# A change to a kernel

A Trainium2 kernel in raw Bass. Each change is traced through the code before it is run; then its result is given, and at the end why.

## The inputs

From the reference program:

~~~python
kernel_name = 'mk_perceiver_d1_seqx_r8_3fe034'
~~~

The reference program's inputs, by name, type and shape:

~~~text
x: float32 [128, 32, 128]
ctx_1024: float32 [128, 257, 128]
mask_BxS_bf1: bool [128, 32]
L0_xattn_attn_norm_w: float32 [2, 128]
L0_xattn_Wq: float32 [2, 128, 1024]
L0_xattn_Wk: float32 [2, 128, 1024]
L0_xattn_Wv: float32 [2, 128, 1024]
L0_xattn_Wo: float32 [2, 1024, 128]
L0_xattn_bo: float32 [2, 128]
L0_xattn_cross_norm_w: float32 [2, 128]
L0_xattn_cWq: float32 [2, 128, 1024]
L0_xattn_cWk: float32 [2, 128, 1024]
L0_xattn_cWv: float32 [2, 128, 1024]
L0_xattn_cWo: float32 [2, 1024, 128]
L0_xattn_cbo: float32 [2, 128]
L0_xattn_ff_norm_w: float32 [2, 128]
L0_xattn_ff_w1: float32 [2, 128, 512]
L0_xattn_ff_b1: float32 [2, 512]
L0_xattn_ff_w2: float32 [2, 512, 128]
L0_xattn_ff_b2: float32 [2, 128]
L0_xattn_norm_out_w: float32 [128]
L0_xattn_proj_w: float32 [128, 128]
L0_xattn_proj_b: float32 [128]
L0_attn_Wq: float32 [128, 128]
L0_attn_Wk: float32 [128, 128]
L0_attn_Wv: float32 [128, 128]
L0_attn_Wo: float32 [128, 128]
L0_ffn_wq: float32 [128, 128]
L0_ffn_bq: float32 [128]
L0_ffn_wk: float32 [128, 128]
L0_ffn_bk: float32 [128]
L0_ffn_wv: float32 [128, 128]
L0_ffn_bv: float32 [128]
L0_ffn_wo: float32 [128, 128]
L0_ffn_bo: float32 [128]
L0_ffn_ln1_g: float32 [128]
L0_ffn_ln1_b: float32 [128]
L0_ffn_ln2_g: float32 [128]
L0_ffn_ln2_b: float32 [128]
L0_ffn_wr: float32 [128, 8]
L0_ffn_w1: float32 [8, 128, 512]
L0_ffn_b1: float32 [8, 512]
L0_ffn_w2: float32 [8, 512, 128]
L0_ffn_b2: float32 [8, 128]
~~~

## The kernel

This version passes the check below. Parts that the changes do not touch are left out, as marked.

~~~python
from contextlib import ExitStack, contextmanager
import numpy as np
import concourse.bass as bass
from concourse import mybir
F32 = mybir.dt.float32
U8 = mybir.dt.uint8
ALU = mybir.AluOpType
ACT = mybir.ActivationFunctionType
AX = mybir.AxisListType
P = 128
B, S, D = 128, 32, 128
BT = P // S
NT = B // BT
LAYERS = 2
NH, DH, ROT = 16, 64, 32
NG = 4
HG = NH // NG
SK = 257
# ... lines 19 to 30 left out
def in_pairs(eng, count, tile):
    with eng.Fori(0, count // 2 - 1) as u:
        tile(2 * u, 0, False)
# ... lines 34 to 39 stand in the diff
    def go(self, ins):
        self.n += 1
        ins.then_inc(self.sem, 1)
    def __call__(self, ins):
        self.go(ins)
        self.eng.wait_ge(self.sem, self.base + self.n)
class Core:
    def __init__(self, nc, dram, stack):
        self.nc, self.dram, self.stack = nc, dram, stack
        self.PS = stack.enter_context(nc.psum_tensor("PS", [P, 8, 512], F32))
        self.X = self.buffer(stack, "X", [P, NT, D])
        self.ident = self.buffer(stack, "ident", [P, P])
# ... lines 52 to 54 left out
        self.rstd = self.buffer(stack, "rstd", [P, NT, 1])
        self.x_tiles = dram["x"].rearrange("(t b) s d -> (b s) t d", b=BT)
    def sem(self, name):
        self.sems.append(self.nc.alloc_semaphore(name=name))
# ... lines 59 to 74 left out
        self.core = core
# ... lines 76 to 107 left out
def build(nc, dram):
    with ExitStack() as top:
        core = Core(nc, dram, top)
# ... lines 111 to 122 left out
        HB = core.buffer(top, "HB", [P, NT, D])
# ... lines 124 to 136 left out
def normalise(core, dst, src, name):
    nc, done = core.nc, core.sem(name)
# ... lines 139 to 145 left out
def heads(width, g):
    per = P // width
    first = g % per + 4 * per * (g // per)
    return range(first, first + 4 * per, per)
def perceiver(core, st):
    nc, dram = core.nc, core.dram
    def buf(name, shape, dt=F32):
        return core.buffer(st, name, shape, dt)
# ... lines 154 to 156 left out
    W = {n: buf("w_" + n, [P, NH * ROT]) for n in ("sqR", "skR", "sqN", "skN", "cqR", "ckR")}
# ... lines 158 to 233 left out
class Rope:
    def __init__(self, nc, step, raw, keep, cos, sin, out, swap):
        self.nc, self.step, self.raw, self.keep, self.cos, self.sin, self.out, self.swap = (
            nc, step, raw, keep, cos, sin, out, swap)
    def first(self):
        self.step.go(self.nc.vector.tensor_tensor(self.keep, self.raw, self.cos, ALU.mult))
        self.step(self.nc.vector.stream_shuffle(self.raw, self.raw, self.swap))
    def second(self):
        self.step(self.nc.vector.tensor_tensor(self.raw, self.raw, self.sin, ALU.mult))
        return self.nc.vector.tensor_tensor(self.out, self.raw, self.keep, ALU.add)
# ... lines 244 to 268 stand in the diff
            SCj = SC.rearrange("p (m j) -> p m j", j=S)
            flat = lambda a: a[:].rearrange("p g n -> p (g n)")
            def per_row(v):
                return v[:].unsqueeze(2).to_broadcast([P, NG * BT, S])
            with nc.Block() as block:
                @block.gpsimd
                def _(pool):
                    nc.gpsimd.memset(QD[:], 0.0).then_inc(s["zeroed"], 1)
                    with pool.Fori(0, NT) as n:
                        pool.wait_ge(s["k_turned"], 2 * n + 2)
                        nc.gpsimd.tensor_copy(allow[:, 0, :], mask_bytes[:, n, :]).then_inc(s["pool_steps"], 1)
                        pool.wait_ge(s["pool_steps"], n + 1)
                        pool.sem_inc(s["held"], 1)
                        nc.gpsimd.tensor_scalar(forbid[:], allow[:], -1.0, BIG, ALU.add,
# ... lines 283 to 291 stand in the diff
                            dve.wait_ge(s["rot_ready"], 2 * n + k + 1)
                            if k == 1:
                                dve.wait_ge(s["q_turned"], n + 1)
                            bc = lambda a: tables[a][:, 0:S].unsqueeze(1).to_broadcast([P, NG * BT, S])
                            rope = Rope(nc, step, view(PS[:, k, :]), view(keep[:]), bc(c), bc(i), view(flat(QR)),
                                        SWAP_HALVES)
                            rope.first()
                            if k == 0:
                                rope.second().then_inc(s["q_turned"], 1)
                                continue
                            step(nc.vector.tensor_tensor(rope.raw, rope.raw, rope.sin, ALU.mult))
                            for pair in range(2):
                                r = slice(64 * pair, 64 * pair + 64)
                                nc.vector.tensor_tensor(K[r, :, pair, :],
# ... lines 306 to 347 stand in the diff
                            nc.scalar.activation(K[r, :, pair, :], PS[r, 3, :].rearrange("p (g n) -> p g n", g=NG),
                                                 ACT.Copy).then_inc(s["k_plain_kept"], 1)
                    def rotated(n):
                        act.wait_ge(s["q_turned"], n + 1)
                        for h in range(HG):
# ... lines 353 to 398 stand in the diff
                                        PS[64 * pair:64 * pair + 64, 4, g * P + b * S:g * P + (b + 1) * S],
# ... lines 400 to 429 stand in the diff
        names = ("h_ready", "hT_ready", "hT_kept", "rot_ready", "q_turned", "q_rot_spread", "q_plain_ready",
                 "q_plain_kept", "ctxT_ready", "ctxT_kept", "last_kept", "k_ready", "k_turned", "scores_ready",
                 "top_ready", "exp_done", "inverse_ready", "pT_ready", "pT_kept", "u_ready", "last_part_ready",
                 "u_normed", "uT_ready", "uT_kept", "out_ready", "x_added", "dve_steps", "zeroed", "held")
        self.sems = {n: core.sem("cross_" + n) for n in names}
        self.sems["ctx_loaded"] = [core.sem(f"cross_ctx_loaded{b}") for b in range(BT)]
    def run(self, W, VO, QK, norm_row, bias_row, tables, last_rows_T):
        core, nc, PS, X, s = self.core, self.core.nc, self.core.PS, self.core.X, self.sems
        NS = BT * NG
        NK = 2 * BT
        KEEP_Q, KEEP_K, ADD = 3, 3, 1
        TILE_STEPS = NK * KEEP_K + KEEP_Q + ADD
        ctx = core.dram["ctx"]
        with ExitStack() as st:
            def buf(name, shape):
                return core.buffer(st, "cross_" + name, shape)
            H, HT = buf("H", [P, D]), buf("HT", [P, P])
# ... lines 447 to 454 left out
            PR = [buf(f"PR{i}", [P, SK]) for i in range(4)]
            PT = [buf(f"PT{i}", [P, 2, P]) for i in range(2)]
            last_part = [buf(f"last_part{i}", [P, D]) for i in range(2)]
            U = [buf(f"U{i}", [P, D]) for i in range(2)]
            UT = buf("UT", [P, NH, BT, S])
            minus_top, total, inverse = buf("minus_top", [P, NS]), buf("total", [P, NS]), buf("inverse", [P, NS])
            def pair(src):
                return tables[src][:].unsqueeze(1).to_broadcast([P, 2, SK])
# ... lines 463 to 474 stand in the diff
                    def load(t, b):
                        row = BT * t + b
                        sp.dma_start(C[b][:], ctx[row, 0:2 * P, :].rearrange("(c p) d -> p c d", p=P))\
# ... lines 478 to 482 left out
                    with sp.Fori(0, NT - 1) as t:
                        for b in range(BT):
                            sp.wait_ge(s["u_normed"], t * NS + NG * (b + 1))
                            load(t + 1, b)
                @block.gpsimd
                def _(pool):
# ... lines 489 to 495 left out
                    def tile(n, parity, first, last):
                        for q in range(NS):
# ... lines 498 to 502 left out
                            pool.wait_ge(s["inverse_ready"], NS * n + q + 1)
                            wait(pool, "u_normed", NS * n + q - 1)
                            pool.sem_inc(s["held"], 1)
                            nc.gpsimd.tensor_scalar(last_part[q % 2][:], last_bc[b][:], PR[q % 4][:, SK - 1:SK],
                                                    inverse[:, q:q + 1], ALU.mult, ALU.mult)\
# ... lines 508 to 514 stand in the diff
                        nc.vector.scalar_tensor_tensor(H[:], X[:, n, :], core.rstd[:, n, :], norm_row[:],
                                                       ALU.mult, ALU.mult).then_inc(s["h_ready"], 1)
                    def key_rope(step, b, half):
                        return Rope(nc, step, PS[:, 0:2, 0:SK], keep[:], pair("cos_k"), pair("sin_k"),
                                    KR[b % 2][:, 2 * half:2 * half + 2, :], SWAP_HALVES)
                    def keys_first(step, n, b, half):
                        dve.wait_ge(s["k_ready"], NK * n + 2 * b + half + 1)
                        wait(dve, "k_turned", NK * n + 2 * b + half)
                        key_rope(step, b, half).first()
                    def keys_second(step, n, b, half):
                        key_rope(step, b, half).second().then_inc(s["k_turned"], 1)
# ... lines 526 to 530 left out
                    def add_out(step, n):
                        dve.wait_ge(s["out_ready"], n + 1)
                        nc.vector.tensor_tensor(X[:, n, :], X[:, n, :], PS[:, 6, 0:D], ALU.add)\
                          .then_inc(s["x_added"], 1)
                        dve.wait_ge(s["x_added"], n + 1)
                        step.go(nc.vector.tensor_tensor(X[:, n, :], X[:, n, :], bias_row[:], ALU.add))
                    def tile(n, parity, first, last):
                        step = Steps(dve, s["dve_steps"], 2 * KEEP_K + KEEP_Q + n * TILE_STEPS - (0 if first else ADD))
                        for q in range(NS + 2 * last):
                            b, g = divmod(q, NG)
                            if q < NS:
# ... lines 542 to 549 stand in the diff
                                nc.vector.reciprocal(inverse[:, r:r + 1], total[:, r:r + 1])\
                                  .then_inc(s["inverse_ready"], 1)
                            if q >= 2 or not first:
                                r = (q - 2) % NS
                                dve.wait_ge(s["u_ready"], NS * n + q - 1)
                                dve.wait_ge(s["last_part_ready"], NS * n + q - 1)
                                dve.wait_ge(s["inverse_ready"], NS * n + q - 1)
                                wait(dve, "uT_ready", NS * n + q - 3)
# ... lines 558 to 563 stand in the diff
                                add_out(step, n - 1)
                            if q == 8 and not last:
                                dve.wait_ge(s["rot_ready"], n + 2)
                                query_rope(step, 6).first()
                            if q == 9 and not last:
                                query_rope(step, 6).second().then_inc(s["q_turned"], 1)
                        assert step.n == TILE_STEPS - ADD * first - (2 * KEEP_K + KEEP_Q) * last
                    step = Steps(dve, s["dve_steps"], 0)
                    hidden(0)
                    keys_first(step, 0, 0, 0)
                    keys_second(step, 0, 0, 0)
                    dve.wait_ge(s["rot_ready"], 1)
                    query_rope(step, 5).first()
# ... lines 577 to 583 stand in the diff
                    def keep_ctxT(n, b):
                        act.wait_ge(s["ctxT_ready"], BT * n + b + 1)
                        nc.scalar.activation(ctxT[:, b % BT, 0:2 * P], PS[:, 6, 0:2 * P],
                                             ACT.Copy).then_inc(s["ctxT_kept"], 1)
                    def keep_hT(n, bank):
                        act.wait_ge(s["hT_ready"], n + 1)
                        nc.scalar.activation(HT[:], PS[:, bank, 0:P], ACT.Copy).then_inc(s["hT_kept"], 1)
# ... lines 591 to 595 left out
                    def spread(n, parity, h):
                        act.wait_ge(s["q_turned"], n + 1)
# ... lines 598 to 600 left out
                    def tile(n, parity, first, last):
                        for q in range(NS + 3 * last):
                            b, g = divmod(q, NG)
                            if q < NS:
                                act.wait_ge(s["top_ready"], NS * n + q + 1)
                                wait(act, "pT_ready", NS * n + q - 3)
                                wait(act, "last_part_ready", NS * n + q - 3)
                                nc.scalar.activation(PR[q % 4][:], PS[:, 2 + q % 2, 0:SK], ACT.Exp,
                                                     bias=minus_top[:, q:q + 1],
                                                     accum_out=total[:, q:q + 1]).then_inc(s["exp_done"], 1)
                            if (1 <= q or not first) and q <= NS:
                                act.wait_ge(s["pT_ready"], NS * n + q)
                                wait(act, "u_ready", NS * n + q - 2)
                                nc.scalar.activation(PT[(q - 1) % 2][:].rearrange("p c n -> p (c n)"),
                                                     PS[:, 4, 0:2 * P], ACT.Copy).then_inc(s["pT_kept"], 1)
                            if q >= 3 or not first:
                                act.wait_ge(s["uT_ready"], NS * n + q - 2)
# ... lines 618 to 632 left out
                    keep_hT(0, 7)
                    for g in range(NG):
                        keep_plain(0, 0, g, (2, 3, 4, 7)[g])
# ... lines 636 to 642 stand in the diff
                        pe.wait_ge(s["ctx_loaded"][b % BT], 32 * (n + b // BT) + 32)
                        for c in range(2):
                            ins = nc.tensor.transpose(PS[:, 6, c * P:(c + 1) * P], C[b % BT][:, c, :], core.ident[:])
                        ins.then_inc(s["ctxT_ready"], 1)
                    def keys(n, b, half):
                        pe.wait_ge(s["ctxT_kept"], BT * n + b + 1)
                        pe.wait_ge(s["last_kept"], BT * n + b + 1)
                        wait(pe, "k_turned", NK * n + 2 * b + half)
                        for i in range(2):
                            g = 2 * half + i
                            ins = nc.tensor.matmul(PS[:, i, 0:SK], W["ckR"][:, g * P:(g + 1) * P],
                                                   ctxT[:, b % BT, :], start=True, stop=True)
                        ins.then_inc(s["k_ready"], 1)
                    def turn_h(n, bank):
                        pe.wait_ge(s["h_ready"], n + 1)
                        nc.tensor.transpose(PS[:, bank, 0:P], H[:], core.ident[:]).then_inc(s["hT_ready"], 1)
                    def rotary_queries(bank):
# ... lines 660 to 662 left out
                        ins.then_inc(s["rot_ready"], 1)
                    def plain_queries(g, bank):
                        for h in range(HG):
                            ins = nc.tensor.matmul(PS[:, bank, h * P:(h + 1) * P], QK[:, g * HG + h, :], HT[:],
                                                   start=True, stop=True)
                        ins.then_inc(s["q_plain_ready"], 1)
                    def out_tile(n):
                        pe.wait_ge(s["uT_kept"], NS * n + NS)
                        for h in range(NH):
                            ins = nc.tensor.matmul(PS[:, 6, 0:D], UT[:, h].rearrange("p b i -> p (b i)"),
                                                   VO[:, h, :], start=(h == 0), stop=(h == NH - 1))
                        ins.then_inc(s["out_ready"], 1)
                    def bank6(n, q, last):
# ... lines 676 to 684 stand in the diff
                            turn_h(n + 1, 6)
                        if q == 6:
                            if last:
                                pe.wait_ge(s["x_added"], n)
                            else:
                                pe.wait_ge(s["hT_kept"], n + 2)
# ... lines 691 to 693 left out
                        if q == 7:
                            pe.wait_ge(s["ctxT_kept"], BT * n + 4)
                            rotary_queries(6)
                        if q == 10:
                            pe.wait_ge(s["q_turned"], n + 2)
# ... lines 699 to 702 left out
                        if q in PLAIN_AT:
                            g = PLAIN_AT.index(q)
                            if g in (0, 3):
                                pe.wait_ge(s["ctxT_kept"], BT * n + (5 if g == 0 else 6))
# ... lines 707 to 709 left out
                    def tile(n, parity, first, last):
                        for q in range(NS + 3 * last):
                            b, g = divmod(q, NG)
                            if q < NS:
# ... lines 714 to 719 left out
                                if g % 2 == 0:
                                    pe.wait_ge(s["k_turned"], NK * n + 2 * b + g // 2 + 1)
                                wait(pe, "exp_done", NS * n + q - 1)
                                out = PS[:, 2 + q % 2, 0:SK]
                                nc.tensor.matmul(out, QN[parity][:, g, b].rearrange("p h i -> p (h i)"),
                                                 ctxT[:, b, :], start=True, stop=False)
# ... lines 726 to 734 stand in the diff
                                for c in range(2):
                                    ins = nc.tensor.transpose(PS[:, 4, c * P:(c + 1) * P],
                                                              PR[(q - 1) % 4][:, c * P:(c + 1) * P], core.ident[:])
                                ins.then_inc(s["pT_ready"], 1)
                            if (2 <= q or not first) and q <= NS + 1:
                                pe.wait_ge(s["pT_kept"], NS * n + q - 1)
                                wait(pe, "u_normed", NS * n + q - 2)
                                for c in range(2):
                                    ins = nc.tensor.matmul(PS[:, 5, 0:D], PT[q % 2][:, c, :],
# ... lines 744 to 754 stand in the diff
                    keys(0, 0, 0)
                    pe.wait_ge(s["hT_kept"], 1)
                    rotary_queries(5)
                    for g in range(NG):
# ... lines 759 to 765 stand in the diff
    def __init__(self, core):
        self.core = core
        names = ("h_ready", "hT_ready", "hT_kept", "hidden_ready", "gelu_done", "out_ready", "added", "done")
        self.sems = {n: core.sem("ffn_" + n) for n in names}
    def run(self, W1, W2, b1, norm_row, bias_row):
        core, nc, PS, s = self.core, self.core.nc, self.core.PS, self.sems
# ... lines 772 to 774 left out
        with ExitStack() as st:
            H = core.buffer(st, "ffn_H", [P, 4, D])
            HT = core.buffer(st, "ffn_HT", [P, 4 * P])
            G = [core.buffer(st, f"ffn_G{i}", [P, FC, 4 * P]) for i in range(2)]
            with nc.Block() as block:
                @block.vector
                def _(dve):
                    def front(n):
                        for j in range(4):
                            nc.vector.scalar_tensor_tensor(H[:, j, :], X4[:, n, j, :], R4[:, n, j, :], norm_row[:],
                                                           ALU.mult, ALU.mult).then_inc(s["h_ready"], 1)
                        dve.wait_ge(s["hT_ready"], n + 1)
                        nc.vector.tensor_copy(HT[:], PS[:, 0, :]).then_inc(s["hT_kept"], 1)
                    def tile(n, parity, last):
                        if not last:
                            front(n + 1)
                        dve.wait_ge(s["out_ready"], n + 1)
                        nc.vector.tensor_tensor(X4[:, n], X4[:, n], PS[:, 5, :].rearrange("p (j d) -> p j d", j=4),
                                                ALU.add).then_inc(s["added"], 1)
                        dve.wait_ge(s["added"], n + 1)
                        nc.vector.tensor_tensor(X4[:, n], X4[:, n], bias_row[:].unsqueeze(1).to_broadcast([P, 4, D]),
                                                ALU.add).then_inc(s["done"], 1)
# ... lines 797 to 801 left out
                    def tile(n, parity, last):
                        for c in range(FC):
                            act.wait_ge(s["hidden_ready"], FC * n + c + 1)
                            nc.scalar.activation(G[parity][:, c, :], PS[:, 1 + c, :], ACT.Gelu,
                                                 bias=b1[:, c:c + 1]).then_inc(s["gelu_done"], 1)
                    in_pairs(act, NU, tile)
                @block.tensor
                def _(pe):
                    def front(n, first):
                        pe.wait_ge(s["h_ready"], 4 * n + 4)
                        for j in range(4):
                            ins = nc.tensor.transpose(PS[:, 0, j * P:(j + 1) * P], H[:, j, :], core.ident[:])
                        ins.then_inc(s["hT_ready"], 1)
                        pe.wait_ge(s["hT_kept"], n + 1)
                        for c in range(FC):
                            if not first:
                                pe.wait_ge(s["gelu_done"], FC * (n - 1) + c + 1)
                            nc.tensor.matmul(PS[:, 1 + c, :], W1[:, c * P:(c + 1) * P], HT[:],
                                             start=True, stop=True).then_inc(s["hidden_ready"], 1)
                    def tile(n, parity, last):
                        if not last:
                            front(n + 1, False)
                        else:
                            pe.wait_ge(s["added"], n)
                        pe.wait_ge(s["gelu_done"], FC * n + FC)
                        for j in range(4):
                            for c in range(FC):
                                ins = nc.tensor.matmul(PS[:, 5, j * D:(j + 1) * D],
                                                       G[parity][:, c, j * P:(j + 1) * P],
                                                       W2[:, c, :], start=(c == 0), stop=(c == FC - 1))
                        ins.then_inc(s["out_ready"], 1)
                    front(0, True)
                    in_pairs(pe, NU, tile)
def project(core, st, HB):
    nc, PS, dram = core.nc, core.PS, core.dram
# ... lines 837 to 841 left out
    loaded, h_ready, hT_ready, hT_kept, out_ready, added, done = (
        core.sem("proj_" + n) for n in ("loaded", "h_ready", "hT_ready", "hT_kept", "out_ready", "added", "done"))
    H = core.buffer(st, "proj_H", [P, 4, D])
    HT = core.buffer(st, "proj_HT", [P, 4 * P])
    Wp = core.buffer(st, "proj_W", [P, D])
    norm_row, bias_row = core.buffer(st, "proj_norm", [P, D]), core.buffer(st, "proj_bias", [P, D])
# ... lines 848 to 887 left out
class SmallAttention:
    def __init__(self, core, st):
        self.core = core
        buf = lambda name, shape: core.buffer(st, "small_" + name, shape)
# ... lines 892 to 896 left out
        self.H, self.HT = buf("H", [P, D]), buf("HT", [P, P])
# ... lines 898 to 900 left out
        self.PR, self.PT = buf("PR", [P, NG, P]), buf("PT", [P, NG, P])
        self.picked, self.OT = buf("picked", [P, BT, HG, S]), buf("OT", [P, BT, S])
    def run(self, X, rotary):
        core, nc, PS, dram = self.core, self.core.nc, self.core.PS, self.core.dram
# ... lines 905 to 909 left out
        W, rows, tables, H, HT = self.W, self.rows, self.tables, self.H, self.HT
# ... lines 911 to 917 left out
        SC = PS[:, 0:4, 0:P].rearrange("p g (b j) -> p g b j", j=S)
        FRONT_STEPS, BACK_STEPS = (7, 5) if rotary else (3, 6)
        def per_row(v):
            return v[:].unsqueeze(3).to_broadcast([P, NG, BT, S])
        def all_tiles(eng, tile):
            with eng.Fori(0, NT - 1) as n:
                tile(n, False)
            tile(NT - 1, True)
        with nc.Block() as block:
# ... lines 927 to 931 left out
            def _(dve):
                def hidden(step, n):
                    norm = nc.vector.tensor_scalar(H[:], X[:, n, :], core.mean_var[:, n, 0:1], core.rstd[:, n, :],
                                                   ALU.subtract, ALU.mult)
                    if rotary:
                        norm.then_inc(h_ready, 1)
                    else:
                        step(norm)
                        step(nc.vector.tensor_tensor(H[:], H[:], rows["g"][:], ALU.mult))
                        nc.vector.tensor_tensor(H[:], H[:], rows["b"][:], ALU.add).then_inc(h_ready, 1)
                def queries_keys(step, n):
                    view = lambda a: a.rearrange("p (b i) -> p b i", i=S)
                    dve.wait_ge(qkv_ready, n + 1)
                    for k, out in enumerate((self.Q, self.K)):
                        raw = PS[:, 6, k * P:(k + 1) * P]
                        if rotary:
# ... lines 948 to 952 left out
                            done = rope.second()
                        else:
                            done = nc.vector.tensor_scalar(out[:], raw, self.cols[:, k:k + 1],
# ... lines 956 to 1003 left out
            def _(act):
                def keep_hT(n):
                    act.wait_ge(hT_ready, n + 1)
                    nc.scalar.activation(HT[:], PS[:, 4, 0:P], ACT.Copy).then_inc(hT_kept, 1)
                def tile(n, last):
                    if not last:
                        keep_hT(n + 1)
                    act.wait_ge(shifted, n + 1)
                    nc.scalar.activation(SC, SC, ACT.Exp).then_inc(exp_done, 1)
                    act.wait_ge(pT_ready, n + 1)
                    nc.scalar.activation(self.PT[:].rearrange("p g n -> p (g n)"), PS[:, 5, :],
                                         ACT.Copy).then_inc(pT_kept, 1)
# ... lines 1016 to 1018 left out
            def _(pe):
                def front(n):
                    pe.wait_ge(h_ready, n + 1)
                    nc.tensor.transpose(PS[:, 4, 0:P], H[:], core.ident[:]).then_inc(hT_ready, 1)
                    pe.wait_ge(hT_kept, n + 1)
                    nc.tensor.matmul(PS[:, 6, 0:P], W["q"][:], HT[:], start=True, stop=True)
                    nc.tensor.matmul(PS[:, 6, P:2 * P], W["k"][:], HT[:], start=True, stop=True)
                    nc.tensor.matmul(PS[:, 6, 2 * P:3 * P], HT[:], W["v"][:], start=True,
                                     stop=True).then_inc(qkv_ready, 1)
# ... lines 1028 to 1059 left out
def experts(core, st, HB):
    nc, PS, dram, X = core.nc, core.PS, core.dram, core.X
    buf = lambda name, shape: core.buffer(st, "moe_" + name, shape)
# ... lines 1063 to 1069 left out
    H, HT = buf("H", [P, 4, D]), buf("HT", [P, 4 * P])
# ... lines 1071 to 1132 left out
    with nc.Block() as block:
# ... lines 1134 to 1145 left out
            nc.vector.tensor_tensor(E[:], L[:], each(row), ALU.subtract).then_inc(S_("shifted"), 1)
# ... lines 1147 to 1192 left out
        def _(pe):
            pe.wait_ge(S_("masks_ready"), 1)
            for k, m in enumerate((M1, M2)):
                flat = m[:].rearrange("p t e -> p (t e)")
# ... lines 1197 to 1346 left out
def kernel(**inputs):
# ... lines 1348 to 1352 left out
    dram = {n: nc.dram_tensor("in_" + n, a.shape, mybir.dt.from_np(a.dtype), kind="ExternalInput").ap()
            for n, a in arrays.items()}
    dram["out"] = nc.dram_tensor("out", (B, S, D), F32, kind="ExternalOutput").ap()
# ... lines 1356 to 1358 left out
~~~

## The check

Each version is built for the chip and then run in the instruction-level simulator with its race detector on. The run must end, and the outputs must be finite and agree with the reference within bounds. A version can fail by a data race, a semaphore race, a deadlock, NaN or inf, wrong values, a read of memory that it has not written, or a refusal by the build. The simulator fills memory that was never written with NaN and refuses most reads of bytes that still belong to an earlier tile. The race detector takes semaphore waits and drains, with what follows from them, as order. Queue order serves between TensorE's matmuls and transposes, except in the row-tile case below; on another engine it does not order a compute instruction's write after an earlier compute instruction's read, whatever the distance. It also counts as data races, when nothing orders them, two engines on one PSUM bank and 32-partition quadrant, reads included; two matmuls from different row tiles of one tiling mode into one bank and quadrant; and two Pool instructions in which different Q7 cores both read or both write the same 16 partitions, the cores being counted from each operand's start partition. A wait on an engine's compute instruction covers its earlier compute instructions. Most reads of SBUF or PSUM bytes last written under another tensor's name are refused, padding included.

## Change 1, to the kernel above

~~~diff
--- before.py
+++ after.py
@@ -34,6 +34,12 @@
         tile(2 * u + 1, 1, False)
     tile(count - 2, 0, False)
     tile(count - 1, 1, True)
+def in_slots(eng, slot):
+    slot(0, 0, True, False)
+    with eng.Fori(0, NT // 2 - 1) as u:
+        slot(2 * u + 1, 1, False, False)
+        slot(2 * u + 2, 0, False, False)
+    slot(NT - 1, 1, False, True)
 class Steps:
     def __init__(self, eng, sem, base):
         self.eng, self.sem, self.base, self.n = eng, sem, base, 0
@@ -244,25 +250,26 @@
 class SelfAttention:
     def __init__(self, core):
         self.core = core
-        names = ("h_ready", "hT_ready", "hT_kept", "rot_ready", "plain_ready", "q_turned", "k_turned",
+        names = ("h_ready", "hv_ready", "x_added", "hT_ready", "hT_kept", "rot_ready", "plain_ready", "q_turned", "k_turned",
                  "q_rot_spread", "q_plain_spread", "k_plain_kept", "mask_ready", "scores_ready", "shifted",
                  "exp_done", "probs_ready", "pT_ready", "pT_kept", "uT_ready", "uT_kept", "out_ready", "dve_steps",
                  "pool_steps", "zeroed", "held")
         self.sems = {n: core.sem("self_" + n) for n in names}
     def run(self, W, VO, norm_row, bias_row, tables, mask_bytes):
         core, nc, PS, X, s = self.core, self.core.nc, self.core.PS, self.core.X, self.sems
-        FRONT_STEPS, BACK_STEPS = 6, 7
+        ROPE, SOFTMAX, ADD = 6, 5, 1
         with ExitStack() as st:
             def buf(name, shape):
                 return core.buffer(st, "self_" + name, shape)
-            H = [buf(f"H{i}", [P, D]) for i in range(2)]
+            H, HV = buf("H", [P, D]), buf("HV", [P, D])
             HT = buf("HT", [P, P])
             keep = buf("keep", [P, NG * P])
             QR = buf("QR", [P, NG, P])
             QD, K = buf("QD", [P, NG, 2, BT, 2, S]), buf("K", [P, NG, 2, P])
             allow, forbid = buf("allow", [P, 1, P]), buf("forbid", [P, 1, P])
             top, total, inverse = buf("top", [P, NG * BT]), buf("total", [P, NG * BT]), buf("inverse", [P, NG * BT])
-            PR, PT = buf("PR", [P, NG, P]), buf("PT", [P, NG, P])
+            PR = [buf(f"PR{i}", [P, NG, P]) for i in range(2)]
+            PT = buf("PT", [P, NG, P])
             UT = buf("UT", [P, NH, BT, S])
             SC = PS[:, 4, :]
             SC3 = SC.rearrange("p (g n) -> p g n", g=NG)
@@ -283,9 +290,9 @@
                                                 ALU.mult).then_inc(s["mask_ready"], 1)
                 @block.vector
                 def _(dve):
-                    def hidden(n, parity):
-                        nc.vector.scalar_tensor_tensor(H[parity][:], X[:, n, :], core.rstd[:, n, :], norm_row[:],
-                                                       ALU.mult, ALU.mult).then_inc(s["h_ready"], 1)
+                    def hidden(n, dst, done):
+                        nc.vector.scalar_tensor_tensor(dst[:], X[:, n, :], core.rstd[:, n, :], norm_row[:],
+                                                       ALU.mult, ALU.mult).then_inc(s[done], 1)
                     def turn(step, n):
                         view = lambda a: a.rearrange("p (m i) -> p m i", i=S)
                         for k, (c, i) in enumerate((("cos_q", "sin_q"), ("cos_k", "sin_k"))):
@@ -306,42 +313,52 @@
                                                         PS[r, 1, :].rearrange("p (g n) -> p g n", g=NG),
                                                         keep[r].rearrange("p (g n) -> p g n", g=NG),
                                                         ALU.add).then_inc(s["k_turned"], 1)
-                    def tile(n, parity, last):
+                    def add_out(step, n):
+                        dve.wait_ge(s["out_ready"], n + 1)
+                        nc.vector.tensor_tensor(X[:, n, :], X[:, n, :], PS[:, 5, 0:D], ALU.add)\
+                          .then_inc(s["x_added"], 1)
+                        dve.wait_ge(s["x_added"], n + 1)
+                        step(nc.vector.tensor_tensor(X[:, n, :], X[:, n, :], bias_row[:], ALU.add))
+                    def slot(m, parity, first, last):
                         if not last:
-                            hidden(n + 1, 1 - parity)
-                        step = Steps(dve, s["dve_steps"], FRONT_STEPS + n * (FRONT_STEPS + BACK_STEPS))
-                        dve.wait_ge(s["scores_ready"], n + 1)
-                        dve.wait_ge(s["mask_ready"], n + 1)
+                            hidden(m + 1, H, "h_ready")
+                        if not first:
+                            hidden(m - 1, HV, "hv_ready")
+                        step = Steps(dve, s["dve_steps"], ROPE + m * (ROPE + SOFTMAX + ADD) - (0 if first else ADD))
+                        dve.wait_ge(s["scores_ready"], m + 1)
+                        dve.wait_ge(s["mask_ready"], m + 1)
                         step(nc.vector.tensor_tensor(SC3, SC3, allow[:].to_broadcast([P, NG, P]), ALU.mult))
                         step(nc.vector.tensor_tensor(SC3, SC3, forbid[:].to_broadcast([P, NG, P]), ALU.add))
                         step(nc.vector.tensor_reduce(top[:], SCj, AX.X, ALU.max))
                         nc.vector.tensor_tensor(SCj, SCj, per_row(top), ALU.subtract).then_inc(s["shifted"], 1)
-                        dve.wait_ge(s["exp_done"], n + 1)
+                        dve.wait_ge(s["exp_done"], m + 1)
                         step(nc.vector.tensor_reduce(total[:], SCj, AX.X, ALU.add))
                         step(nc.vector.reciprocal(inverse[:], total[:]))
-                        nc.vector.tensor_tensor(PR[:].rearrange("p g (b j) -> p (g b) j", j=S), SCj,
+                        nc.vector.tensor_tensor(PR[parity][:].rearrange("p g (b j) -> p (g b) j", j=S), SCj,
                                                 per_row(inverse), ALU.mult).then_inc(s["probs_ready"], 1)
                         if not last:
-                            turn(step, n + 1)
-                        dve.wait_ge(s["out_ready"], n + 1)
-                        step(nc.vector.tensor_tensor(X[:, n, :], X[:, n, :], PS[:, 5, 0:D], ALU.add))
-                        step(nc.vector.tensor_tensor(X[:, n, :], X[:, n, :], bias_row[:], ALU.add))
-                        assert step.n == BACK_STEPS + (0 if last else FRONT_STEPS)
-                    hidden(0, 0)
+                            turn(step, m + 1)
+                        if not first:
+                            add_out(step, m - 1)
+                        assert step.n == SOFTMAX + ROPE * (not last) + ADD * (not first)
+                    hidden(0, H, "h_ready")
                     turn(Steps(dve, s["dve_steps"], 0), 0)
-                    in_pairs(dve, NT, tile)
+                    in_slots(dve, slot)
+                    hidden(NT - 1, HV, "hv_ready")
+                    add_out(Steps(dve, s["dve_steps"], ROPE * NT + SOFTMAX * NT + ADD * (NT - 1)), NT - 1)
                 @block.scalar
                 def _(act):
                     def keep_hT(n):
                         act.wait_ge(s["hT_ready"], n + 1)
                         nc.scalar.activation(HT[:], PS[:, 5, 0:P], ACT.Copy).then_inc(s["hT_kept"], 1)
-                    def plain(n):
+                    def plain_queries(n):
                         act.wait_ge(s["plain_ready"], 2 * n + 1)
                         for x in range(HG):
                             r = slice(32 * x, 32 * x + 32)
                             nc.scalar.activation(QD[r, :, (x // 2 + 1) % 2, :, x % 2, :], PS[r, 2, :].rearrange(
                                 "p (g b i) -> p g b i", g=NG, b=BT), ACT.Copy, scale=DH ** -0.5)\
                               .then_inc(s["q_plain_spread"], 1)
+                    def plain_keys(n):
                         act.wait_ge(s["plain_ready"], 2 * n + 2)
                         for pair in range(2):
                             r = slice(64 * (1 - pair), 64 * (1 - pair) + 64)
@@ -353,46 +370,59 @@
                             r = slice(32 * h, 32 * h + 32)
                             nc.scalar.activation(QD[r, :, h // 2, :, h % 2, :], QR[r].rearrange(
                                 "p g (b i) -> p g b i", b=BT), ACT.Copy).then_inc(s["q_rot_spread"], 1)
-                    def tile(n, parity, last):
-                        if not last:
-                            keep_hT(n + 1)
-                        act.wait_ge(s["shifted"], n + 1)
-                        nc.scalar.activation(SC, SC, ACT.Exp).then_inc(s["exp_done"], 1)
-                        if not last:
-                            plain(n + 1)
+                    def keep_pT(n):
                         act.wait_ge(s["pT_ready"], n + 1)
                         nc.scalar.activation(flat(PT), PS[:, 5, :], ACT.Copy).then_inc(s["pT_kept"], 1)
+                    def keep_uT(n):
                         for b in range(BT):
                             act.wait_ge(s["uT_ready"], BT * n + b + 1)
                             nc.scalar.activation(UT[:, :, b, :], PS[:, 6 + b % 2, :].rearrange("p (h i) -> p h i", i=S),
                                                  ACT.Copy).then_inc(s["uT_kept"], 1)
+                    def slot(m, parity, first, last):
                         if not last:
-                            rotated(n + 1)
+                            keep_hT(m + 1)
+                            plain_queries(m + 1)
+                        act.wait_ge(s["shifted"], m + 1)
+                        nc.scalar.activation(SC, SC, ACT.Exp).then_inc(s["exp_done"], 1)
+                        if not first:
+                            keep_pT(m - 1)
+                        if not last:
+                            plain_keys(m + 1)
+                        if not first:
+                            keep_uT(m - 1)
+                        if not last:
+                            rotated(m + 1)
                     act.wait_ge(s["zeroed"], 1)
                     keep_hT(0)
-                    plain(0)
+                    plain_queries(0)
+                    plain_keys(0)
                     rotated(0)
-                    in_pairs(act, NT, tile)
+                    in_slots(act, slot)
+                    keep_pT(NT - 1)
+                    keep_uT(NT - 1)
                 @block.tensor
                 def _(pe):
-                    def front(n, parity):
+                    def turn_h(n):
                         pe.wait_ge(s["h_ready"], n + 1)
-                        nc.tensor.transpose(PS[:, 5, 0:P], H[parity][:], core.ident[:]).then_inc(s["hT_ready"], 1)
-                        pe.wait_ge(s["hT_kept"], n + 1)
-                        project(2, "sqN", "plain_ready")
-                        project(3, "skN", "plain_ready")
-                        project(0, "sqR", "rot_ready")
+                        nc.tensor.transpose(PS[:, 5, 0:P], H[:], core.ident[:]).then_inc(s["hT_ready"], 1)
                     def project(bank, w, done):
                         for g in range(NG):
                             ins = nc.tensor.matmul(PS[:, bank, g * P:(g + 1) * P], W[w][:, g * P:(g + 1) * P],
                                                    HT[:], start=True, stop=True)
                         ins.then_inc(s[done], 1)
-                    def tile(n, parity, last):
+                    def front(n):
+                        pe.wait_ge(s["hT_kept"], n + 1)
+                        project(2, "sqN", "plain_ready")
+                        project(3, "skN", "plain_ready")
+                        project(0, "sqR", "rot_ready")
+                    def scores(n, last):
                         pe.wait_ge(s["q_plain_spread"], HG * n + HG)
                         pe.wait_ge(s["k_plain_kept"], 2 * n + 2)
                         pe.wait_ge(s["q_rot_spread"], HG * n + HG)
                         pe.wait_ge(s["k_turned"], 2 * n + 2)
                         for g in range(NG):
+                            if g == 2 and not last:
+                                turn_h(n + 1)
                             for pair in range(2):
                                 for b in range(BT):
                                     ins = nc.tensor.matmul(
@@ -400,30 +430,44 @@
                                         QD[:, g, pair, b].rearrange("p h i -> p (h i)"),
                                         K[:, g, pair, b * S:(b + 1) * S], start=True, stop=True)
                         ins.then_inc(s["scores_ready"], 1)
-                        if not last:
-                            front(n + 1, 1 - parity)
+                    def turn_probs(n, parity, last=False):
+                        if last:
+                            pe.wait_ge(s["x_added"], n)
                         pe.wait_ge(s["probs_ready"], n + 1)
                         for g in range(NG):
-                            ins = nc.tensor.transpose(PS[:, 5, g * P:(g + 1) * P], PR[:, g, :], core.ident[:])
+                            ins = nc.tensor.transpose(PS[:, 5, g * P:(g + 1) * P], PR[parity][:, g, :], core.ident[:])
                         ins.then_inc(s["pT_ready"], 1)
-                        if not last:
-                            project(1, "skR", "rot_ready")
+                    def output(n):
+                        pe.wait_ge(s["hv_ready"], n + 1)
                         pe.wait_ge(s["pT_kept"], n + 1)
                         for b in range(BT):
                             if b >= 2:
                                 pe.wait_ge(s["uT_kept"], BT * n + b - 1)
                             r = slice(b * S, (b + 1) * S)
-                            nc.tensor.matmul(PS[:, 6 + b % 2, :], H[parity][r, :], flat(PT)[r],
+                            nc.tensor.matmul(PS[:, 6 + b % 2, :], HV[r, :], flat(PT)[r],
                                              start=True, stop=True).then_inc(s["uT_ready"], 1)
                         pe.wait_ge(s["uT_kept"], BT * n + BT)
                         for h in range(NH):
                             ins = nc.tensor.matmul(PS[:, 5, 0:D], UT[:, h].rearrange("p b i -> p (b i)"), VO[:, h, :],
                                                    start=(h == 0), stop=(h == NH - 1))
                         ins.then_inc(s["out_ready"], 1)
+                    def slot(m, parity, first, last):
+                        scores(m, last)
+                        if not last:
+                            front(m + 1)
+                        if not first:
+                            turn_probs(m - 1, 1 - parity, last)
+                        if not last:
+                            project(1, "skR", "rot_ready")
+                        if not first:
+                            output(m - 1)
                     pe.wait_ge(s["zeroed"], 1)
-                    front(0, 0)
+                    turn_h(0)
+                    front(0)
                     project(1, "skR", "rot_ready")
-                    in_pairs(pe, NT, tile)
+                    in_slots(pe, slot)
+                    turn_probs(NT - 1, (NT - 1) % 2, True)
+                    output(NT - 1)
 class CrossAttention:
     def __init__(self, core):
         self.core = core
@@ -463,12 +507,6 @@
             def wait(eng, name, value):
                 if not (isinstance(value, int) and value <= 0):
                     eng.wait_ge(s[name], value)
-            def all_tiles(eng, tile):
-                tile(0, 0, True, False)
-                with eng.Fori(0, NT // 2 - 1) as u:
-                    tile(2 * u + 1, 1, False, False)
-                    tile(2 * u + 2, 0, False, False)
-                tile(NT - 1, 1, False, True)
             with nc.Block() as block:
                 @block.sync
                 def _(sp):
@@ -508,7 +546,7 @@
                               .then_inc(s["last_part_ready"], 1)
                     last_column(0, 0)
                     last_column(0, 1)
-                    all_tiles(pool, tile)
+                    in_slots(pool, tile)
                 @block.vector
                 def _(dve):
                     def hidden(n):
@@ -542,8 +580,6 @@
                                 dve.wait_ge(s["scores_ready"], NS * n + q + 1)
                                 nc.vector.tensor_reduce(minus_top[:, q:q + 1], PS[:, 2 + q % 2, 0:SK], AX.X, ALU.max,
                                                         negate=True).then_inc(s["top_ready"], 1)
-                                if not (last and b + 1 == BT):
-                                    (keys_first, keys_second)[g % 2](step, n, b + 1, g // 2)
                             if (q >= 1 or not first) and q <= NS:
                                 r = (q - 1) % NS
                                 dve.wait_ge(s["exp_done"], NS * n + q)
@@ -558,6 +594,8 @@
                                 nc.vector.scalar_tensor_tensor(U[q % 2][:], PS[:, 5, 0:D], inverse[:, r:r + 1],
                                                                last_part[q % 2][:], ALU.mult,
                                                                ALU.add).then_inc(s["u_normed"], 1)
+                            if q < NS and not (last and b + 1 == BT):
+                                (keys_first, keys_second)[g % 2](step, n, b + 1, g // 2)
                             if q == 4 and not last:
                                 hidden(n + 1)
                             if q == 4 and not first:
@@ -577,7 +615,7 @@
                     query_rope(step, 5).second().then_inc(s["q_turned"], 1)
                     keys_first(step, 0, 0, 1)
                     keys_second(step, 0, 0, 1)
-                    all_tiles(dve, tile)
+                    in_slots(dve, tile)
                     add_out(step, NT - 1)
                 @block.scalar
                 def _(act):
@@ -636,7 +674,7 @@
                     for h in range(HG):
                         spread(0, 0, h)
                     keep_ctxT(0, 1)
-                    all_tiles(act, tile)
+                    in_slots(act, tile)
                 @block.tensor
                 def _(pe):
                     def turn_ctx(n, b):
@@ -676,9 +714,6 @@
                         if q == 2:
                             pe.wait_ge(s["q_plain_kept"], NG * n + NG)
                             turn_ctx(n, 2)
-                        if q == 3 and not (isinstance(n, int) and n == 0):
-                            pe.wait_ge(s["ctxT_kept"], BT * n + 3)
-                            out_tile(n - 1)
                         if q == 5 and not last:
                             pe.wait_ge(s["ctxT_kept"], BT * n + 3)
                             wait(pe, "x_added", n)
@@ -726,9 +761,6 @@
                                 nc.tensor.matmul(out, QRd[parity][:, g, b].rearrange("p h i -> p (h i)"),
                                                  KR[b % 2][:, g, :], start=False, stop=True)\
                                   .then_inc(s["scores_ready"], 1)
-                                if g % 2 == 0 and not (last and b + 1 == BT):
-                                    keys(n, b + 1, g // 2)
-                                bank6(n, q, last)
                             if (1 <= q or not first) and q <= NS:
                                 pe.wait_ge(s["exp_done"], NS * n + q)
                                 wait(pe, "pT_kept", NS * n + q - 1)
@@ -744,11 +776,18 @@
                                                            C[(q - 2) % NS // NG][:, c, :], start=(c == 0),
                                                            stop=(c == 1))
                                 ins.then_inc(s["u_ready"], 1)
+                            if q == 3 and not first:
+                                pe.wait_ge(s["ctxT_kept"], BT * n + 3)
+                                out_tile(n - 1)
                             if q >= 3 or not first:
                                 pe.wait_ge(s["u_normed"], NS * n + q - 2)
                                 wait(pe, "uT_kept", NS * n + q - 3)
                                 nc.tensor.transpose(PS[:, 7, 0:P], U[(q - 3) % 2][:], core.ident[:])\
                                   .then_inc(s["uT_ready"], 1)
+                            if q < NS:
+                                if g % 2 == 0 and not (last and b + 1 == BT):
+                                    keys(n, b + 1, g // 2)
+                                bank6(n, q, last)
                     pe.wait_ge(s["zeroed"], 2)
                     turn_ctx(0, 0)
                     turn_h(0, 7)
@@ -759,7 +798,7 @@
                         plain_queries(g, (2, 3, 4, 7)[g])
                     turn_ctx(0, 1)
                     keys(0, 0, 1)
-                    all_tiles(pe, tile)
+                    in_slots(pe, tile)
                     pe.wait_ge(s["ctxT_kept"], BT * NT)
                     out_tile(NT - 1)
 class FeedForward:
~~~

### Trace

1. Hunks in order.
- `in_slots(eng, slot)`: new helper, slots 0, the pairs 2u+1 / 2u+2, and NT-1.
- SelfAttention names gain `hv_ready`, `x_added`. Constants become `ROPE, SOFTMAX, ADD = 6, 5, 1`. `H` is single, `HV` new, `PR` doubled.
- DVE: `hidden(n, dst, done)`, `add_out`, `slot`. The output add trails the softmax by one tile.
- ACT: `plain` split in two; `keep_pT`, `keep_uT` serve tile m-1.
- PE: `turn_h` moves into `scores` (bank 5); `turn_probs` and `output` serve tile m-1.
- CrossAttention: `all_tiles` becomes `in_slots`. DVE key ropes move after the U scaling. PE `keys` and `bank6` move to the end of iteration q, and `out_tile(n - 1)` moves before the `uT` transpose.

2. Loop and parity. NT = 128/4 = 32. `in_slots` gives slot 0 (parity 0), u = 0..14 giving 1..30, then 31 (parity 1). Every tile occurs once with parity m % 2. `turn_probs(m - 1, 1 - parity)` therefore reads the PR of tile m-1, and the epilogue's `(NT - 1) % 2` = 1 matches slot 31.

3. Step counts. `turn` makes 3 steps for k=0 (`first` two, `second` one) and 3 for k=1, so 6. The softmax makes mult, add, top, total and reciprocal, so 5. `add_out` makes 1. Slot 0 starts at 6 and ends at 17; slot 1 starts at 6+12-1 = 17. Slot 31 starts at 377 and adds 5+1, ending at 383. The epilogue base is 192+160+31 = 383. The assert holds in all three kinds of slot.

4. H and h_ready. Can `hidden(m + 1, H, ...)` overwrite H while tile m is being transposed? DVE ran `turn(m)` first, waiting on `rot_ready`, which PE raises after `turn_h(m)`. `turn_h(m+1)` waits `h_ready` m+2, which that `hidden` supplies at the head of slot m. Closed.

5. HV. In slot m, `hidden(m - 1, HV, "hv_ready")` makes `hv_ready` = m, and `output(m-1)` waits for m. The prior reader, `output(m-2)`, was finished by DVE's `out_ready` wait of m-1 in slot m-1. HV takes X[m-1] before `add_out(m-1)` changes it. That later write must be ordered after the read on the same DVE: `hv_ready` leads to PE, then `out_ready`, then the wait in `add_out`. The epilogue uses 32 on both sides.

6. Bank 5, the busiest place. In a middle slot, m = 5:
- `turn_h(6)` writes inside `scores(5)`. The last reader was `add_out(3)` in DVE slot 4, and `h_ready` 7 is incremented after it on DVE, so the wait covers it.
- ACT `keep_hT(6)` reads; `front(6)` waits `hT_kept` 7 before `turn_probs(4)` writes.
- ACT `keep_pT(4)` reads; `output(4)` waits `pT_kept` 5 before the output matmuls write.
- `add_out(4)` reads after `out_ready` 5.

Slot 31 has no `turn_h`. There `turn_probs(30, 0, True)` waits `x_added` 30, the count `add_out(29)` makes. The epilogue waits 31, made by `add_out(30)`. Both are reachable.

7. Other PSUM banks. Banks 0-3 are rewritten after `scores(m)` has waited `k_turned`, `q_plain_spread`, `k_plain_kept` and `q_rot_spread` for tile m. Bank 4 is rewritten by `scores(m)`: the last DVE reader, normalise m-1, precedes `turn(m)`, so `k_turned` 2m+2 covers it. In banks 6 and 7, b=2 and b=3 still wait `uT_kept` before another row tile enters the same bank, and the output group waits all four copies. The Trainium skill's PSUM page asks for ordering by bank and quadrant; each pair has a semaphore.

8. SBUF reuse.
- HT: `keep_hT(m+1)` waits `hT_ready`, whose transpose follows the skR projection of tile m.
- PR[parity]: the read by `turn_probs(m-2)` precedes `out_ready` m-1.
- PT and UT: `pT_ready` and `uT_ready` of m-1 follow the readers of m-2 on PE.
- QD and K: `plain_ready` for m+1 follows `scores(m)`; QR and `keep` are covered through `rot_ready`.
- `inverse`: could the reciprocal of slot m overwrite it under the normalise of slot m-1? DVE self-waits in `turn(m)` lie between and cover the earlier read.
- `allow`, `forbid`: Pool waits `k_turned` 2n+2, raised after the softmax of n-1.

9. Deadlock in self-attention, slot m. PE `scores` needs ACT `rotated(m)` and DVE `turn(m)` of slot m-1. `turn_h` needs DVE's first instruction of slot m, whose predecessor `add_out(m-2)` needs only PE slot m-1. `front` needs ACT's first act of the slot. ACT's exp needs DVE `shifted`, which needs scores and mask only. `turn_probs(m-1)` needs the previous slot's probabilities. `keep_pT` frees `output`, `plain_keys` needs plain projections already issued, and `keep_uT` alternates with `output`. DVE `turn(m+1)` needs banks 0 and 1, issued before `output`; `add_out` comes last. No cycle.

10. Cross, PE order. In iteration q PE now does scores, pT, u, uT, then `keys` and `bank6`. Its added precedents are `exp_done` q, `pT_kept` q-1, `u_normed` q-2 and `uT_kept` q-3, all made by ACT or DVE in iteration q-1. DVE at q needs `exp_done` q, `u_ready` q-1 and `uT_ready` q-3, all issued before `keys(q)`, and only then reaches `keys_first`. At q=0, `keys(n,1,0)` waits `k_turned` NK*n+2, already made; at q=2 it waits +3, from DVE's `keys_second` at q=1. It closes.

11. `out_tile` at q=3. It waits `uT_kept` NS*n. Iteration 2 issued that last transpose, and ACT copies it in iteration 2. The first UT overwrite of tile n needs `uT_ready` NS*n+1, issued after `out_tile` in the same iteration, so the output matmuls read old UT safely. Bank 6 waits `ctxT_kept` 4n+3. Could ACT copy that context after the uT copy of iteration 3? Those ACT lines are left out; however, the passing version blocked pT of q=3 behind the same wait, and ACT's iteration-3 pT copy precedes its uT copy, so the context copy had to precede both. DVE's `add_out` at q=4 then gets `out_ready` n, and `turn_h` at q=5 gets `x_added`.

12. Cross, DVE order. The Steps users (`keys_first`, `keys_second`, `add_out`, `query_rope`) keep their relative order, so counts stand. KR is overwritten after `k_ready`, whose matmul still follows the scores that read the older buffer. H, HT and C reuse is governed by waits that the move leaves in force. Some `PLAIN_AT` and ACT lines are left out; PE still issues `bank6(q)` before scores q+1.

13. Space and sems. PR adds 2 KiB, HV only replaces the second H, and two semaphores are added; the totals cannot be formed, and growth is small. All operands keep their engines and shapes.

14. Forecast: no fault found. The riskiest access is `turn_h` into bank 5 in the middle of `scores`; `pe.wait_ge(s["h_ready"], n + 1)` closes it, with `x_added` guarding the two slots without it. Remaining doubt is in the unprinted cross lines.

Verdict before the run: it passes the check (chance of passing: 88 in 100).

### Result

The version passed the check.

## Why change 1 passed

A near version failed with a data race:

~~~text
PsumBankConflict: PSUM bank conflict (core 0): PE WRITE(PS) and the earlier DVE READ(PS) both use PSUM bank 5, partitions 0-31, and nothing orders them: the earlier instruction is DVE instruction #753 and engine PE is only synchronized with DVE instructions through #752.
Prior Instruction I-1001 : DVE TensorTensor wait:S[self_out_ready]>=R[DVE_tmp_826] out=[dt.float32@X_set:R[DVE_tmp_935][[4096, 128], [1, 128]]] in=[dt.float32@X_set:R[DVE_tmp_935][[4096, 128], [1, 128]], dt.float32@PS_set+2560:[[4096, 128], [1, 128]]] op=AluOpType.add  update:S[self_dve_steps]++1
[cut]
~~~

From that version to this one (the hunks that bear on the fault; 6 others are left out):

~~~diff
--- before.py
+++ after.py
@@ -251,5 +251,5 @@
     def __init__(self, core):
         self.core = core
-        names = ("h_ready", "hv_ready", "hT_ready", "hT_kept", "rot_ready", "plain_ready", "q_turned", "k_turned",
+        names = ("h_ready", "hv_ready", "x_added", "hT_ready", "hT_kept", "rot_ready", "plain_ready", "q_turned", "k_turned",
                  "q_rot_spread", "q_plain_spread", "k_plain_kept", "mask_ready", "scores_ready", "shifted",
                  "exp_done", "probs_ready", "pT_ready", "pT_kept", "uT_ready", "uT_kept", "out_ready", "dve_steps",
@@ -258,5 +258,5 @@
     def run(self, W, VO, norm_row, bias_row, tables, mask_bytes):
         core, nc, PS, X, s = self.core, self.core.nc, self.core.PS, self.core.X, self.sems
-        ROPE, SOFTMAX, ADD = 6, 5, 2
+        ROPE, SOFTMAX, ADD = 6, 5, 1
         with ExitStack() as st:
             def buf(name, shape):
@@ -316,5 +316,7 @@
                     def add_out(step, n):
                         dve.wait_ge(s["out_ready"], n + 1)
-                        step(nc.vector.tensor_tensor(X[:, n, :], X[:, n, :], PS[:, 5, 0:D], ALU.add))
+                        nc.vector.tensor_tensor(X[:, n, :], X[:, n, :], PS[:, 5, 0:D], ALU.add)\
+                          .then_inc(s["x_added"], 1)
+                        dve.wait_ge(s["x_added"], n + 1)
                         step(nc.vector.tensor_tensor(X[:, n, :], X[:, n, :], bias_row[:], ALU.add))
                     def slot(m, parity, first, last):
@@ -429,5 +431,7 @@
                                         K[:, g, pair, b * S:(b + 1) * S], start=True, stop=True)
                         ins.then_inc(s["scores_ready"], 1)
-                    def turn_probs(n, parity):
+                    def turn_probs(n, parity, last=False):
+                        if last:
+                            pe.wait_ge(s["x_added"], n)
                         pe.wait_ge(s["probs_ready"], n + 1)
                         for g in range(NG):
@@ -453,5 +457,5 @@
                             front(m + 1)
                         if not first:
-                            turn_probs(m - 1, 1 - parity)
+                            turn_probs(m - 1, 1 - parity, last)
                         if not last:
                             project(1, "skR", "rot_ready")
@@ -463,5 +467,5 @@
                     project(1, "skR", "rot_ready")
                     in_slots(pe, slot)
-                    turn_probs(NT - 1, (NT - 1) % 2)
+                    turn_probs(NT - 1, (NT - 1) % 2, True)
                     output(NT - 1)
 class CrossAttention:
~~~

Bank 5 could most easily have broken at the end of the loop. `turn_h`, `turn_probs` and `output` write it on PE; `add_out` on DVE reads it last in a slot. In middle slots `turn_h(m + 1)` waits `h_ready` m+2. DVE increments that after `add_out(m-2)`, so the next writes are ordered.

Slot 31 has no `turn_h`. There `turn_probs(30)` waits `probs_ready` 31, raised in slot 30 before that slot's `turn(31)` and `add_out(29)`. The waits of `scores(31)` reach only to `k_turned` 64, which DVE raises just before `add_out(29)`. This fits the near version's message: PE is synchronized through #752, while #753 is the read of `PS[:, 5, 0:D]` behind `self_out_ready`. The register in its wait places it in the loop. The PE write is not named; likely it is the first transpose of `turn_probs(30)`.

This version adds `x_added`: `pe.wait_ge(s["x_added"], n)` waits 30, the count `add_out(29)` makes. In the epilogue it waits 31, made by `add_out(30)`; that second gap in the near version is not run. The checker's rule on one bank and quadrant decides it; the Trainium skill's PSUM page likewise asks for a semaphore guard by bank and quadrant. `ADD` falls to 1 because the PSUM add leaves `dve_steps`.

On a chip. No chip run of this version is shown, and a pass in the simulator leaves that open.

The trace in hindsight. The forecast was right. Step 6 decided it: it saw that slot 31 has no `turn_h` and matched waits 30 and 31 with the counts of `add_out(29)` and `add_out(30)`. Recounted: steps 17, 377 and 383, `k_turned` 2m+2 and `uT_kept` NS*n all agree with the code. Step 11 inferred the place of ACT's context copy from the earlier passing version, because the calls are left out, and step 12 also rested partly on unprinted `PLAIN_AT` and ACT lines. The pass settles those cross doubts, and the space question of step 13, for the build and simulator.

To carry over. When an output add is delayed by a tile, trace each PSUM bank through the last slot and the epilogue, where the transpose whose wait had ordered the bank's reader no longer runs.
